# A change to a kernel

A Trainium2 kernel in Tile. Each change is traced through the code before it is run; then its result is given, and at the end why.

## The inputs

From the reference program:

~~~python
kernel_name = 'mk_gnn_preln_d1_gnn_r8_49c34e'
_drawn_inputs = setup_inputs
def setup_inputs(seed: int=0):
    np.random.seed(seed)
    _w = jnp.asarray
    def _rec_inputs():
        import jax
        import jax.numpy as jnp
        _gk = jax.random.key(seed)
        x = -0.000202 + 1 * jax.random.normal(jax.random.fold_in(_gk, 1), (12500, 128), jnp.float32)
        _s = jax.random.randint(jax.random.fold_in(_gk, 2), (200000,), 0, 12500, jnp.int32)
        _d = jax.random.randint(jax.random.fold_in(_gk, 3), (200000,), 0, 12500, jnp.int32)
        _loop = jnp.arange(12500, dtype=jnp.int32)
        src = jnp.concatenate([_s, _d, _loop])
        dst = jnp.concatenate([_d, _s, _loop])
        _o = jnp.argsort(dst, stable=True)
        src = src[_o]
        dst = dst[_o]
        edge_attr_64 = 0.000155561 + 1.00019 * jax.random.normal(jax.random.fold_in(_gk, 11), (412500, 64), jnp.float32)
        return (x, src, dst, edge_attr_64)
    x, src, dst, edge_attr_64 = _rec_inputs()
    def _L0_gnn_setup():
        import jax, jax.numpy as jnp
        import numpy as np
        N_NODES, N_EDGES = (6250, 75000)
        NODE_DIM, EDGE_DIM = (128, 64)
        H, HD = (4, 32)
        key = jax.random.key(seed)
        k = jax.random.split(key, 6)
        node_features = jax.random.normal(k[0], (N_NODES, NODE_DIM), jnp.float32)
        edge_indices = jax.random.randint(k[1], (2, N_EDGES), 0, N_NODES, jnp.int32)
        edge_features = jax.random.normal(k[2], (N_EDGES, EDGE_DIM), jnp.float32)
        W_node = jax.random.normal(k[3], (H * HD, NODE_DIM), jnp.float32) / np.sqrt(NODE_DIM).astype(np.float32)
        W_edge = jax.random.normal(k[4], (H * HD, EDGE_DIM), jnp.float32) / np.sqrt(EDGE_DIM).astype(np.float32)
        a = jax.random.normal(k[5], (H, 3 * HD), jnp.float32)
        return {'node_features': node_features, 'edge_indices': edge_indices, 'edge_features': edge_features, 'W_node': W_node, 'W_edge': W_edge, 'a': a}
    _L0_gnn_all = _L0_gnn_setup()
    _L0_gnn_in = {k: v for k, v in _L0_gnn_all.items() if k in ('W_node', 'W_edge', 'a')}
    del _L0_gnn_all
    return {'x': x, 'src': src, 'dst': dst, 'edge_attr_64': edge_attr_64, 'L0_gnn_W_node': _L0_gnn_in['W_node'], 'L0_gnn_W_edge': _L0_gnn_in['W_edge'], 'L0_gnn_a': _L0_gnn_in['a']}
def setup_inputs(seed=0):
    import zlib
    import numpy as np
    out = dict(_drawn_inputs(seed))
    spreads = {}
    factors = {}
    for name, (base, spread) in spreads.items():
        noise = np.random.default_rng([zlib.crc32(name.encode()), seed]).standard_normal(out[name].shape)
        drawn = base * np.exp(spread * noise) if base else spread * noise
        out[name] = jnp.asarray(drawn.astype(out[name].dtype))
    for name, factor in factors.items():
        out[name] = (out[name] * factor).astype(out[name].dtype)
    return out
~~~

## The kernel

This version passes the check below. Parts that the changes do not touch are left out, as marked.

~~~python
from contextlib import ExitStack
import concourse.bass as bass
import concourse.tile as tile
from concourse import mybir
from concourse.bass import ds
from concourse.masks import make_identity
from concourse._compat import with_exitstack
F32 = mybir.dt.float32
BF16 = mybir.dt.bfloat16
I32 = mybir.dt.int32
U8 = mybir.dt.uint8
AF = mybir.ActivationFunctionType
OP = mybir.AluOpType
AX = mybir.AxisListType
ENG = mybir.EngineType
P = 128
N = 12500
D = 128
E = 412500
K = 64
H = 4
HD = D // H
T = 7
CE = T * P
CT = 2 * T
NCH = -(-E // CE)
LAST = -(-(E - (NCH - 1) * CE) // P)
SB = 4
CB = 2 * SB - 1
NBT = -(-NCH // CB)
ALONE = 4
# ... lines 32 to 34 left out
MB = 2
MC = MB * CB
W = 32
RING = 4
AHEAD = 4
EARLY = 4
NB = -(-N // P)
NQ = NB * (P // W)
GB = 7
XB = 9
LOOSE = 1
XS = 3
R = 2 * SB * H
NQT = P // R
AW = HD + 3
HB = HD + 1
HS = AW + 1
ROW = H * HS
RUN = 256
BUF = max(CE, MC * 2 * AW)
BANKS = 2
BIG = 2.0**100
ROWSEMS = 8
NODE = H * 4
LEVELS = 5
RINGS = 8192
EPS = 1e-5
WQ = 50
COUNTED = 24
# ... lines 64 to 70 stand in the diff
BLOCK = W * 2 * SPAN + ROW
def tiles_of(c):
    return 0 if c >= NCH else T if c < NCH - 1 else LAST
def chunk_of(b):
    return min(b * CB, NCH)
def merges():
    pairs = [(b, b + MB - 1) for b in range(0, NBT - ALONE, MB)]
    return pairs + [(b, b) for b in range(len(pairs) * MB, NBT)]
def merge_of(b):
    return next((i, j) for i, j in merges() if i <= b <= j)
def chunks_of(first, last):
    return chunk_of(last + 1) - chunk_of(first)
def base_of(b):
    return sum(4 * n for _, n, behind in parts() if behind < b)
def parts():
    got, b0 = [], 0
    for n in [GB] * (NB // GB - 1) + [GB - GB // 2, GB // 2]:
        last = (b0 + n) * P + 2 * W
        b = next((b for _, b in merges() if chunk_of(b + 1) * CE * N >= last * E), NBT - 1)
# ... lines 90 to 108 left out
    out: bass.AP,
):
    nc = tc.nc
    NG = -(-NC2 // P)
    const = ctx.enter_context(tc.tile_pool(name="const", bufs=1))
    dram = ctx.enter_context(tc.tile_pool(name="dram", bufs=1, space=bass.MemoryType.DRAM))
    padded = dram.tile([NB * P + 1, ROW], F32, name="table")
    table = padded[:NB * P, :]
# ... lines 117 to 123 stand in the diff
    tsel = const.tile([P, P // W], F32, name="tsel")
    riota = const.tile([P, W], F32, name="riota")
    nc.gpsimd.iota(riota, pattern=[[1, W]], base=0, channel_multiplier=0,
                   allow_small_or_imprecise_dtypes=True)
    eps = const.tile([P, 1], F32, name="eps")
    nc.gpsimd.memset(eps, EPS)
    rcol = const.tile([P, 1], F32, name="rcol")
    pid_c = const.tile([P, 1], I32, name="pid_c")
    nc.gpsimd.iota(pid_c, pattern=[[0, 1]], base=0, channel_multiplier=1)
    floor = const.tile([P, NC2], F32, name="floor")
    acc = const.tile([P, WQ, AW], F32, name="acc")
    wall = const.tile([P, ROW], F32, name="wall")
    fresh = const.tile([P, 1], I32, name="fresh")
    rel = const.tile([P, NBT, CB], F32, name="rel")
    steps = const.tile([P, JW], F32, name="steps")
    nc.gpsimd.iota(steps, pattern=[[1, JW]], base=-int(FAR), channel_multiplier=0,
                   allow_small_or_imprecise_dtypes=True)
    new = const.tile([P, NC2], F32, name="new")
    shared = const.tile([P, NC2], I32, name="shared")
    q0 = shared[0:1, :]
    q_rel = shared[W:W + 1, :]
    least_b = const.tile([1, NBT, CB + 1], I32, name="least_b")
    wa3 = const.tile([P, 2 * SB, R], F32, name="wa3")
    ext = const.tile([P, NG, 3], F32, name="ext")
    bad = const.tile([1, NC2], F32, name="bad")
    left_row = bad[:, :NSC]
    logits = const.tile([P, T, R], F32, name="logits")
    nc.gpsimd.memset(logits, 0.0)
    pen_sb = const.tile([R, 2, CE + 1], F32, name="pen_sb")
    nc.gpsimd.memset(pen_sb, 0.0)
    total = const.tile([1, 1], I32, name="total")
    marks = const.tile([1, 3, NC2], F32, name="marks")
# ... lines 156 to 158 left out
    for b0, n, b in parts():
        c = chunk_of(b + 1)
        if c < NCH:
            nc.gpsimd.memset(lowest[:, c:c + 1], float((b0 + n) * (P // W)))
    for b in range(NBT):
        if b == NBT - 1 or base_of(b + 1) > base_of(b):
            c = chunk_of(b)
            nc.gpsimd.memset(highest[:, c:c + 1], float(base_of(b) + WQ - JW))
# ... lines 167 to 173 stand in the diff
    gate = const.tile([P, 1], F32, name="gate")
    carry_m = const.tile([P, 1], F32, name="carry_m")
    nc.gpsimd.memset(carry_m, 0.0)
    carry = const.tile([P, AW - 1], F32, name="carry")
    nc.gpsimd.memset(carry, 0.0)
    near_sems = [tc.alloc_semaphore(f"near{k}") for k in range(2)]
    near_done = [0, 0]
# ... lines 181 to 187 stand in the diff
    indices = ctx.enter_context(tc.tile_pool(name="indices", bufs=AHEAD))
    opening = ctx.enter_context(tc.tile_pool(name="ring0", bufs=1))
    second = ctx.enter_context(tc.tile_pool(name="ring1", bufs=1))
    def index(b):
        t = indices.tile([P, CB, 2, T], I32, name="ends")
        nc.sync.dma_start(t.rearrange("p q w t -> p (q w t)"), ends[:, chunk_of(b) * 2 * T:(chunk_of(b) + CB) * 2 * T])
        return t
    with (
        tc.manual_schedule(),
        tc.tile_pool(name="prep3", bufs=2) as p3,
        tc.tile_pool(name="prep1", bufs=1) as p1,
        tc.tile_pool(name="prep2", bufs=2) as p2,
        tc.tile_pool(name="prep_ps1", bufs=1, space=bass.MemoryType.PSUM) as pp1,
        tc.tile_pool(name="prep_ps", bufs=2, space=bass.MemoryType.PSUM) as pps,
    ):
# ... lines 203 to 209 left out
        first = p1.tile([P, 1], F32, name="first")
        nc.scalar.activation(first, eps, AF.Sqrt)
# ... lines 212 to 227 left out
        def load_extents():
            for g in range(NG):
                n = min(P, NC2 - g * P)
                dch = p3.tile([P, XB, D], F32, name="xg", bufs=5).rearrange("p b d -> p (b d)")[:, :CE].bitcast(I32)
                nc.sync.dma_start(dch[:n, :], dstc[g * P:g * P + n, :])
                loaded.append(dch)
        def lines():
            t = p3.tile([P, XB, D], F32, name="xg", bufs=5).rearrange("p b d -> p (b d)")
            return t[:, :NC2], t[:, NC2:2 * NC2]
        def extent(g):
            n = min(P, NC2 - g * P)
            dch = loaded[g]
            pen = p3.tile([P, XB, ROW], F32, name="rows", bufs=4).rearrange("p b d -> p (b d)")[:, :CE + 1]
            rise = p3.tile([P, XB, D], F32, name="xg", bufs=5).rearrange("p b d -> p (b d)")[:, :CE - 1].bitcast(I32)
            nc.vector.memset(pen[:, ::CE], -BIG)
# ... lines 243 to 299 left out
        def normalize(u):
            s = u.s
            u.hn = p2.tile([P, XS, D], F32, name="hn", bufs=3)
            for i in range(u.m):
# ... lines 304 to 307 left out
                else:
                    nc.scalar.activation(u.hn[:, i, :], s.x[:, k, :].rearrange("p b d -> p (b d)"), AF.Identity,
                                         scale=s.rstd[:, k], bias=s.shift[:, k])
# ... lines 311 to 335 left out
        def keep_near():
# ... lines 337 to 339 left out
            turned = p1.tile([NB, P, H], F32, name="turned")
# ... lines 341 to 343 left out
        groups, units, measured, rooted = [], [], [], []
# ... lines 345 to 369 left out
        def edge_matrix():
            pe = pp1.tile([P, H], F32, name="pw")
            nc.tensor.matmul(pe, we.rearrange("p s k -> p (s k)"), a_diag[:, 2, :], start=True, stop=True)
            for s in range(2):
                for j in range(CB):
                    c = 2 * j + s
                    at = (j + (j >= SB)) * R + (c if c < CB else c + 1) % (CB + 1) * H
                    if j == CB // 2:
                        at = CB // 2 * R + (c % CB * H + R if s else (CB - 1) * H)
                    nc.vector.tensor_copy(wa3.rearrange("p j r -> p (j r)")[s * K:(s + 1) * K, at:at + H],
                                          pe[s * K:(s + 1) * K, :])
        def chunk_ranges():
# ... lines 382 to 412 left out
            later, last = lines()
# ... lines 414 to 476 left out
    work = stack.enter_context(tc.tile_pool(name="work", bufs=1))
    rings = [opening, second] + [stack.enter_context(tc.tile_pool(name=f"ring{k}", bufs=1)) for k in range(2, RING)]
    ps = stack.enter_context(tc.tile_pool(name="ps", bufs=1, space=bass.MemoryType.PSUM))
    bank = ps.tile([P, 2 * T * R + W + GB * 4], F32, name="exr")
    both_ps = bank[:, :2 * T * R].rearrange("p (w t r) -> p w t r", w=2, t=T)
    ex_ps = both_ps[:, 0, :, :]
    rows_ps = bank[:, 2 * T * R:2 * T * R + W]
    em_ps = bank[:, 2 * T * R + W:]
# ... lines 485 to 487 left out
    one_ps = more_ps[:, 512 - MC * JW:].rearrange("p (b j c) -> p b j c", b=MB, c=CB)
    z_ps = ps.tile([4 * R, CE], F32, name="z")
    sums_ps = ps.tile([P, 4 * RUN], F32, name="pa")
    wide_ps = sums_ps.rearrange("p (g c) -> p g c", g=2)[:, :, :SPAN]
    summed = [0]
    def open_sums():
        summed[0] += 1
        at = summed[0] % 4 * RUN
        return sums_ps[:, at:at + RUN]
    nc.scalar.copy(rows_ps, riota)
    away = work.tile([P, CB * T], I32, name="away")
    pick = work.tile([P, T, CB, W * H // 2], F32, name="pick")
    class Batch:
        pass
    def load(s):
        odd = s.b % 2
        s.eft = work.tile([P, SB, CE], F32, name="eft")
        k0 = (s.c0 + odd) * K
        n = SB - odd
        nc.sync.dma_start(s.eft[:, :n, :], ef[k0:k0 + n * P, :].rearrange("(j p) e -> p j e", p=P))
    def load_near(s):
        _, at = nc.values_load_multi_w_load_instructions(
            least_b[0:1, s.b, :s.chunks], engines=[ENG.SP], min_val=0, max_val=(NB * P - W) * NODE,
# ... lines 511 to 521 stand in the diff
            s.pick = rings[NBT % RING].tile([P, T * CB, ROW], F32, name="hs").rearrange("p i c -> p (i c)")[
# ... lines 523 to 528 stand in the diff
        nc.vector.tensor_tensor(bits_ps, away[:, None, :].to_broadcast([P, LEVELS, CB * T]),
                                power[:, :, None].to_broadcast([P, LEVELS, CB * T]), op=OP.bitwise_and)
        for k in range(LEVELS):
            n = W * H >> (k + 1)
            bit = bits_ps[:, k, :].rearrange("p (q t) -> p t q", t=T)[:, :, :s.chunks]
            if k:
                more = s.pick[:, :, :s.chunks, n:2 * n]
# ... lines 536 to 541 stand in the diff
        s.hs = rings[s.b % RING].tile([P, T * CB, ROW], F32, name="hs")
    def clear_rows(s):
        s.tiles = []
        for t in range(T):
            for q in range(s.chunks):
                if t >= tiles_of(s.c0 + q):
                    nc.vector.memset(s.hs[:, t * CB + q, :], 0.0)
                if t < tiles_of(s.c0 + q):
                    s.tiles.append((t, q))
    def gather(s, behind=None):
        if behind is not None:
            hold = nc.gpsimd.memset(gate, 0.0)
            tc.add_manual_dep(hold.ins, behind.ins.name,
                              mybir.DependencyInfo(mybir.DependencyClass.Sync, mybir.DependencyReason.DATA))
        for t, q in s.tiles:
            load = nc.gpsimd.indirect_dma_start(
                out=s.hs[:, t * CB + q, :], out_offset=None, in_=table[:, :],
                in_offset=bass.IndirectOffsetOnAxis(ap=s.ends[:, q, 0, t:t + 1], axis=0))
            if s.b == NBT - 1 and t >= EARLY:
                by_itself(load, "late", late_sems, late_done, 0)
            else:
                by_itself(load, f"rows{s.b}", row_sems, row_done, s.b % ROWSEMS)
    def by_itself(load, group, sems, done, k):
        load.then_inc(sems[k], 16)
        done[k] += 16
        tc.add_to_no_dep_group(group, load.ins)
# ... lines 568 to 576 stand in the diff
        rows = pens[s.c0:s.c0 + CB, :]
        by_itself(nc.sync.dma_start(s.pen[:CB * H, :], rows[:, None, :].to_broadcast([CB, H, CE + 1])),
                  f"pen{s.b}", pen_sems, pen_done, s.b % 2)
    def own_half(s, product):
        tc.add_to_no_dep_group(f"z{s.b}", product.ins)
        return product
    def on_half(s, step):
        tc.declare_no_dep(step.ins, group=f"z{s.b + 1}", reason="the next batch has other partitions")
        tc.add_manual_dep(step.ins, s.made.ins.name, mybir.DependencyInfo(mybir.DependencyClass.Sync, mybir.DependencyReason.DATA))
    def begin(s):
        at = s.b % 4 * R
        s.z = z_ps[at:at + R, :]
        for part in (slice(0, HALF), slice(HALF, CE)):
            if s.b % 2 == 0:
                own_half(s, nc.tensor.matmul(z_ps[at:at + 2 * R, part], wa3[:, NEXT:NEXT + 2, :].rearrange("p j r -> p (j r)"),
                                             s.eft[:, NEXT, part], start=True, stop=False, skip_group_check=True))
            for j in range(NEXT):
                s.made = own_half(s, nc.tensor.matmul(
                    s.z[:, part], wa3[:, j + s.b % 2 * (SB + 1), :], s.eft[:, j, part],
                    start=False, stop=(j == NEXT - 1), skip_group_check=True))
    def mark(s):
        if s.b < NBT - 1:
            s.hot = work.tile([P, ROUNDS, CB, W], F32, name="hot", bufs=2)
            dk = work.tile([P, T, CB], I32, name="dk")
            nc.vector.tensor_scalar(dk.rearrange("p t q -> p q t"), s.ends[:, :, 1, :], W - 1, None, op0=OP.bitwise_and)
            nc.vector.tensor_tensor(s.hot[:, :ROUNDS - 1, :, :].rearrange("p t q r -> p t (q r)").rearrange(
                                        "p t (q r) -> p t q r", r=W),
                                    rows_ps[:, None, None, :].to_broadcast([P, ROUNDS - 1, CB, W]),
                                    dk[:, ::2, :, None].to_broadcast([P, ROUNDS - 1, CB, W]), op=OP.is_equal)
            nc.vector.tensor_tensor(s.hot[:, ROUNDS - 1, :, :], s.hot[:, ROUNDS - 2, :, :], s.hot[:, 0, :, :], op=OP.subtract)
            nc.vector.tensor_tensor(split_ps, dk[:, 1::2, :], dk[:, 0:T - 1:2, :], op=OP.not_equal)
            return
        s.hot = work.tile([P, SB, CE], F32, name="eft").rearrange("p j e -> p (j e)")[
            :, :T * CB * W].rearrange("p (t q r) -> p t q r", q=CB, r=W)
        dk = work.tile([P, T, CB], I32, name="dk")
        nc.vector.tensor_scalar(dk.rearrange("p t q -> p q t"), s.ends[:, :, 1, :], W - 1, None, op0=OP.bitwise_and)
        nc.vector.tensor_tensor(s.hot.rearrange("p t q r -> p (t q) r"), rows_ps[:, None, :].to_broadcast([P, T * CB, W]),
                                dk.rearrange("p t q -> p (t q)")[:, :, None].to_broadcast([P, T * CB, W]), op=OP.is_equal)
    def weigh(s):
        last = EARLY * CB if s.b == NBT - 1 else T * CB
        s.fence = landed(nc.vector, f"rows{s.b}", row_sems, row_done, s.b % ROWSEMS,
               s.hs[:, :last, :], *([s.ends[:, :, :, :]] if s.b < NBT - 1 else []))
        open_weights(s)
        if s.b < NBT - 1:
            landed(nc.vector, f"pen{s.b}", pen_sems, pen_done, s.b % 2, s.pen)
    def open_weights(s):
        s.zst = work.tile([P, T, R], F32, name="zst")
        s.pair = work.tile([P, 2, BUF], F32, name="a")[:R, :, :CE]
# ... lines 625 to 656 stand in the diff
        else:
# ... lines 658 to 664 stand in the diff
        highest_of(s, t0, t1)
        turn_weights(s, t0, t1)
    spans = ((0, EARLY), (EARLY, T))
    def sum_part(s, t0, t1):
        pa = open_sums()
        got = pa[:, :s.chunks * AW].rearrange("p (q d) -> p d q", d=AW)
        held = [min(tiles_of(s.c0 + q), t1) for q in range(s.chunks)]
        for q in range(s.chunks):
            if held[q] <= t0:
                nc.vector.memset(got[:, :, q], 0.0)
        for q in range(s.chunks):
            if held[q] > t0:
                multiply(s, q, t0, held[q])
                add_up(s, pa, q, t0, held[q])
        return got
    def first_part(s):
        landed(nc.vector, f"pen{s.b}", pen_sems, pen_done, s.b % 2, s.pen)
        nc.vector.memset(s.pen[:, EARLY * P:EARLY * P + 1], -BIG)
        s.breaks = work.tile([P, s.chunks, len(spans)], F32, name="breaks")
        nc.vector.memset(s.breaks, 0.0)
        nc.vector.tensor_copy(s.breaks[:, :, 0], new[:, s.c0:s.c0 + s.chunks])
        weigh(s)
        weigh_part(s, *spans[0])
        s.first = sum_part(s, *spans[0])
    def second_part(s):
# ... lines 690 to 700 stand in the diff
            rows, rows, ex_ps[:, t0:t1, q * H:(q + 1) * H, None].to_broadcast([P, t1 - t0, H, HB]), op=OP.mult)
    def add_up(s, pa, q, t0, t1):
        for t in range(t0, t1):
            for h in range(H):
                scattered[s.b] = nc.tensor.matmul(
                    pa[h * W:(h + 1) * W, q * AW:(q + 1) * AW], s.hot[:, t, q, :],
                    s.hs[:, t * CB + q, h * HS:h * HS + AW],
                    start=(t == t0), stop=(t == t1 - 1), tile_position=(0, h * W))
    def scatter(s):
# ... lines 710 to 732 stand in the diff
                wide_ps[:, g, :], s.hot[:, k, g * NEXT:g * NEXT + SB, :].rearrange("p q r -> p (q r)"),
                flat[:, at:at + SPAN], start=start, stop=(k == ROUNDS - 1))
            tc.declare_no_dep(scattered[s.b].ins, s.fence, reason="DVE's products are behind that wait")
# ... lines 736 to 748 stand in the diff
                at = g * (SPAN - HALFROW) + h * HS
                by_itself(nc.scalar.dma_start(turned[h * W:(h + 1) * W, q, :],
# ... lines 751 to 765 stand in the diff
        nc.vector.tensor_tensor(first, heads[0], heads[1], op=OP.subtract)
        nc.vector.tensor_scalar(first, first, 0.0, float(WQ - JW), op0=OP.max, op1=OP.min)
    def shift_sums(n, done, engine):
        keep = min(WQ - 4 * n, NQ - 4 * done)
        nc.vector.tensor_copy(acc[:, :keep, :], acc[:, 4 * n:4 * n + keep, :])
        engine.memset(acc[:, keep:, :], 0.0)
    def columns(b, k):
        _, got = nc.values_load_multi_w_load_instructions(
# ... lines 774 to 780 stand in the diff
        flat = (AW - 1) * (n + 1)
        ended = c0 + count == NCH
# ... lines 783 to 790 stand in the diff
        nc.vector.tensor_scalar(mc[:, :n], m, 0.0, None, op0=OP.max)
        nc.vector.tensor_tensor_scan(run[:, 1:n + 1], breaks, mc[:, :n], run[:, 0:1],
                                     op0=OP.add, op1=OP.max)
        if not ended:
            nc.vector.tensor_copy(carry_m, run[:, n:n + 1])
        dif = work.tile([P, 2, MC], F32, name="dif")
        nc.vector.tensor_tensor(dif[:, 1, :n], m, run[:, 1:n + 1], op=OP.subtract)
        nc.vector.tensor_tensor(dif[:, 0, :n], run[:, 0:n], run[:, 1:n + 1], op=OP.subtract)
        nc.vector.tensor_tensor(dif[:, 0, :n], dif[:, 0, :n], breaks, op=OP.add)
        nc.vector.tensor_scalar(f[:, HD + 1, 1:n + 1], breaks, 1.0 / BIG, 1.0, op0=OP.mult, op1=OP.add)
# ... lines 801 to 817 stand in the diff
        put = up[:, :JW * AW].rearrange("p (j d) -> p j d", d=AW)
        for i, v in enumerate(got):
            spread_out = work.tile([P, 2, BUF], F32, name="a").rearrange("p w c -> p (w c)")[
                :, :JW * AW * each].rearrange("p (j d c) -> p j d c", j=JW, d=AW)
            ends_of = val[:, :, step + i * CB * step:1 + (i * CB + each) * step:step]
            nc.vector.tensor_tensor(spread_out, ends_of[:, None, :, :].to_broadcast([P, JW, AW, each]),
                                    one[:, i, :, None, :each].to_broadcast([P, JW, AW, each]), op=OP.mult)
            nc.vector.tensor_reduce(put, spread_out, AX.X, OP.add)
            sums = acc[:, ds(v, JW), :]
            nc.vector.tensor_tensor(sums, sums, put, op=OP.add)
# ... lines 828 to 838 left out
    def add_windows(row):
        both = work.tile([1, NC2], F32, name="both")
        nc.vector.tensor_tensor(both, row, bad, op=OP.add)
        late_f = work.tile([1, 1], F32, name="late_f")
        nc.vector.tensor_reduce(late_f, both, AX.X, OP.add)
        nc.vector.tensor_copy(both, row)
        by_step = both.rearrange("p (s c) -> p s c", c=2)
# ... lines 846 to 848 left out
        nc.vector.tensor_reduce(sum_f, left_row, AX.X, OP.add)
        nc.vector.tensor_tensor(both, q0, lowest, op=OP.is_lt)
        more_f = work.tile([1, 1], F32, name="more_f")
        nc.vector.tensor_reduce(more_f, both, AX.X, OP.add)
        nc.vector.tensor_tensor(late_f, late_f, more_f, op=OP.add)
        nc.vector.tensor_tensor(both[:, :NCH], q0[:, :NCH], highest[:, :NCH], op=OP.is_gt)
        nc.vector.tensor_reduce(more_f, both[:, :NCH], AX.X, OP.add)
        nc.vector.tensor_tensor(late_f, late_f, more_f, op=OP.add)
        nc.vector.tensor_scalar(late_f, late_f, 1.0, None, op0=OP.min)
        nc.vector.tensor_tensor(total, late_f, sum_f, op=OP.mult)
    held_x = {}
    def by_head(what, b0, n, h):
        return what[b0 * P:b0 * P + n * W, h * HD:(h + 1) * HD].rearrange("(q i) d -> i q d", i=W)
    def of_part(b0, n):
        return min(4 * n, (N - b0 * P) // W), max(0, min(4 * n * W, N - b0 * P) % W)
    def load_part(pool, b0, n, xg=None):
        full, left = of_part(b0, n)
        if xg is None:
            xg = pool.tile([P, GB * 4, HD], F32, name="xg")
        if full < 4 * n:
            nc.vector.memset(xg[:, full:4 * n, :], 0.0)
        for h in range(H):
            nc.sync.dma_start(xg[h * W:(h + 1) * W, :full, :], by_head(x, b0, full, h))
            if left:
                nc.sync.dma_start(xg[h * W:h * W + left, full, :], x[N - left:N, h * HD:(h + 1) * HD])
        return xg
    def finish(pool, em, b0, n, sums):
        full, left = of_part(b0, n)
        xg = held_x.pop(b0, None)
        if xg is None:
            xg = load_part(pool, b0, n)
        em = em[:, :n * 4]
        nc.scalar.activation(em, sums[:, :, AW - 1], AF.Exp, scale=-1.0)
        rest = pool.tile([P, GB * 4], F32, name="rest")[:, :n * 4]
        nc.vector.tensor_scalar(rest, sums[:, :, HD + 1], -1.0, float(E), op0=OP.mult, op1=OP.add)
        nc.vector.tensor_tensor(em, em, rest, op=OP.mult)
        nc.vector.tensor_tensor(em, em, sums[:, :, HD], op=OP.add)
        nc.vector.reciprocal(em, em)
        wgt = pool.tile([P, 2, BUF], F32, name="a").rearrange("p w c -> p (w c)")[:, :GB * 4 * HD].rearrange("p (q d) -> p q d", d=HD)
        nc.vector.tensor_tensor(wgt[:, :n * 4, :], sums[:, :, :HD], em[:, :, None].to_broadcast([P, n * 4, HD]),
                                op=OP.mult)
        part = xg[:, :n * 4, :]
        nc.vector.tensor_tensor(part, part, wgt[:, :n * 4, :], op=OP.add)
        def store():
            for h in range(H):
                engine = nc.scalar if h % 2 else nc.sync
                engine.dma_start(by_head(out, b0, full, h), xg[h * W:(h + 1) * W, :full, :])
                if left:
                    engine.dma_start(out[N - left:N, h * HD:(h + 1) * HD], xg[h * W:h * W + left, full, :])
        return store
    batches = {}
    def batch(b):
        if b not in batches:
            s = batches[b] = Batch()
            s.b = b
            s.hs = None
            s.c0 = chunk_of(b)
            s.chunks = chunk_of(b + 1) - s.c0
        return batches[b]
    stores = []
    def close(s):
        first, last = merge_of(s.b)
        if s.b != last:
            return
        merge(first, chunk_of(first), chunks_of(first, last), *merged.pop(first))
        for b0, n, behind in parts():
            if behind == last:
                at = 4 * b0 - base_of(last)
                stores.append(finish(work, em_ps, b0, n, acc[:, at:at + 4 * n, :]))
        if last < NBT - 1 and base_of(last + 1) > base_of(last):
            shift_sums((base_of(last + 1) - base_of(last)) // 4, base_of(last + 1) // 4,
                       nc.gpsimd if last == NBT - 2 else nc.vector)
    with tc.manual_schedule():
        for k in range(AHEAD):
            batch(k).ends = early[k]
        for k in range(3):
            open_rows(batch(k))
        for k in range(2):
# ... lines 927 to 932 stand in the diff
        load(batch(1))
        spread(batch(0))
        choose(batch(0))
        begin(batch(1))
        for b in range(NBT - 1):
            s = batch(b)
            batches.pop(b - 3, None)
# ... lines 940 to 946 stand in the diff
                for b0, n, behind in parts():
                    if behind == k and not held_x:
                        held_x[b0] = load_part(work, b0, n)
            if b:
                gather(batch(b + 1), scattered.get(b + 1 - RING))
            if b + 2 < NBT:
# ... lines 953 to 958 stand in the diff
                mark(batch(b + 1))
            weigh(s)
# ... lines 961 to 989 stand in the diff
            if b + 2 < NBT:
                begin(batch(b + 2))
            if b == COUNTED:
                add_windows(count_windows())
            if b == 1:
                nc.scalar.copy(acc.rearrange("p q d -> p (q d)"), carry_m.to_broadcast([P, WQ * AW]))
                near_columns()
            if soon:
# ... lines 998 to 1004 stand in the diff
        s = batch(NBT - 1)
        for store in stores:
            store()
        stores.clear()
        kept = rings[(NBT - 2) % RING].tile([P, T * CB, ROW], F32, name="hs").rearrange("p i c -> p (i c)")[
            :, :GB * D].rearrange("p (q d) -> p q d", d=HD)
        for b0, n, behind in parts():
            if behind == s.b:
                held_x[b0] = load_part(work, b0, n, kept)
        merged[s.b] = second_part(s)
# ... lines 1015 to 1017 left out
    work = stack.enter_context(tc.tile_pool(name="rest", bufs=1))
    ps = stack.enter_context(tc.tile_pool(name="rest_ps", bufs=1, space=bass.MemoryType.PSUM))
    everything = work.tile([P, NQ * AW], F32, name="everything")
    full = everything.rearrange("p (q d) -> p q d", d=AW)
    def window():
# ... lines 1023 to 1026 left out
        nc.vector.memset(neg_big, -BIG)
# ... lines 1028 to 1032 left out
        nc.sync.dma_start(tn, near.rearrange("(b p) h -> p b h", p=P))
# ... lines 1034 to 1046 left out
        nc.vector.scalar_tensor_tensor(hit, left_row, 0.0, down, op0=OP.is_gt, op1=OP.mult)
        first = work.tile([1, 1], F32, name="first")
        nc.vector.tensor_reduce(first, hit, AX.X, OP.max)
        sel = work.tile([1, NSC], F32, name="sel")
        nc.vector.tensor_scalar(sel, down, first, None, op0=OP.is_equal)
# ... lines 1052 to 1067 left out
        nc.vector.tensor_scalar(none, first, 0.0, 1e6, op0=OP.is_equal, op1=OP.mult)
# ... lines 1069 to 1079 left out
        eft = work.tile([P, CE], F32, name="eft")
# ... lines 1081 to 1087 left out
        hs = work.tile([P, CT, ROW], F32, name="hs")
# ... lines 1089 to 1101 left out
        nc.vector.tensor_scalar(far, rel, float(W), float(W), op0=OP.is_ge, op1=OP.mult)
        nc.vector.tensor_scalar(rel, rel, 0.0, float(W), op0=OP.is_lt, op1=OP.mult)
# ... lines 1104 to 1121 left out
        pen = work.tile([P, CT, W], F32, name="pen")
        nc.scalar.activation(pen, hot, AF.Identity, scale=BIG, bias=neg_big)
        pz = ps.tile([P, CE], F32, name="pz2")
        for part in (slice(0, HALF), slice(HALF, CE)):
# ... lines 1126 to 1136 left out
        groups = [(c, f, w, u) for c in range(2) for f, w, u in groups_of(T)]
# ... lines 1138 to 1181 left out
        att = work.tile([P, CT, H], F32, name="att")
        nc.vector.tensor_tensor(att, pe[:, :CT, :H], z, op=OP.add)
        nc.vector.scalar_tensor_tensor(att, att, 0.2, att, op0=OP.mult, op1=OP.max)
        nc.vector.tensor_tensor(att, att, pe[:, :CT, H:], op=OP.subtract)
        nc.vector.tensor_scalar(att, att, 0.0, None, op0=OP.min)
# ... lines 1187 to 1204 left out
        for c in range(2):
            sums = full[:, ds(q[c], 2), :AW - 1]
# ... lines 1207 to 1230 left out
def kernel(x, src, dst, edge_attr_64, L0_gnn_W_node, L0_gnn_W_edge, L0_gnn_a):
# ... lines 1232 to 1241 left out
    def listed(side_by_side):
        both = np.stack([v.reshape(NC2, T, P) for v in (s, d)], axis=1)
# ... lines 1244 to 1266 left out
~~~

## The check

Each version is built for the chip and then run in the instruction-level simulator with its race detector on. The run must end, and the outputs must be finite and agree with the reference within bounds. A version can fail by a data race, a semaphore race, a deadlock, NaN or inf, wrong values, a read of memory that it has not written, or a refusal by the build. The simulator fills memory that was never written with NaN and refuses most reads of bytes that still belong to an earlier tile. Tile gives a tile its slot at its first write; tiles of one tag take their slots in the order in which the code first writes them, while other ready work may be reordered; a deadlock over slots is found when the kernel is built.

## Change 1, to the kernel above

~~~diff
--- before.py
+++ after.py
@@ -64,7 +64,6 @@
 JW = 8
 FAR = 64.0
 ROUNDS = 5
-PAIRS = ((0, 2), (2, 4), (4, T))
 NEXT = 3
 HALFROW = 2 * HS
 SPAN = NEXT * ROW + HALFROW
@@ -117,7 +116,7 @@
     near = dram.tile([NB * P, H], F32, name="near")
     near_b = near.bitcast(U8).rearrange("n c -> (n c)")
     pens = dram.tile([NC2, CE + 1], F32, name="pens")
-    wide = dram.tile([SB * BLOCK], F32, name="wide")
+    wides = [dram.tile([SB * BLOCK], F32, name=f"wide{k}") for k in range(4)]
     ident = const.tile([P, P], F32, name="ident")
     make_identity(nc, ident)
     rsame = const.tile([P, W], F32, name="rsame")
@@ -167,7 +166,7 @@
     for at in sorted({base_of(b) for b in range(NBT)}):
         of = [b for b in range(NBT) if base_of(b) == at]
         nc.gpsimd.memset(bases[:, chunk_of(of[0]):chunk_of(of[-1] + 1)], float(at))
-    lw = const.tile([P, CB, W * H], F32, name="lw")
+    lws = const.tile([P, 2, CB, W * H], F32, name="lws")
     power = const.tile([P, LEVELS], I32, name="power")
     for k in range(LEVELS):
         nc.vector.memset(power[:, k:k + 1], W >> (k + 1))
@@ -181,7 +180,7 @@
     late_sems, late_done = [tc.alloc_semaphore("late")], [0]
     pen_sems = [tc.alloc_semaphore(f"pen{k}") for k in range(2)]
     pen_done = [0, 0]
-    wide_sems, wide_done = [tc.alloc_semaphore("wide")], [0]
+    wide_sems, wide_done = [tc.alloc_semaphore(f"wide{k}") for k in range(2)], [0, 0]
     turn_sems, turn_done = [tc.alloc_semaphore("turned")], [0]
     row_sems = [tc.alloc_semaphore(f"rows{k}") for k in range(ROWSEMS)]
     row_done = [0] * ROWSEMS
@@ -511,11 +510,12 @@
             skip_runtime_bounds_check_because="a dst is at most N, and N + W at most NB * P")
         for i, v in enumerate(at):
             by_itself(nc.sync.dma_start(
-                lw[:, i, :].bitcast(U8),
+                lws[:, s.b % 2, i, :].bitcast(U8),
                 near_b[ds(v, W * NODE)].rearrange("(o c) -> o c", o=1).to_broadcast([P, W * NODE])),
                 f"near{s.b}", near_sems, near_done, s.b % 2)
     def spread(s):
-        landed(nc.scalar, f"near{s.b}", near_sems, near_done, s.b % 2, lw[:, :, :])
+        lw = lws[:, s.b % 2]
+        landed(nc.scalar, f"near{s.b}", near_sems, near_done, s.b % 2, lw)
         n = W * H // 2
         s.pick = pick
         if s.b == NBT - 1:
@@ -523,6 +523,7 @@
                 :, :T * CB * n].rearrange("p (t q k) -> p t q k", t=T, q=CB)
         nc.scalar.copy(s.pick[:, :, :s.chunks, :], lw[:, None, :s.chunks, :n].to_broadcast([P, T, s.chunks, n]))
     def choose(s):
+        lw = lws[:, s.b % 2]
         nc.vector.tensor_tensor(
             away.rearrange("p (q t) -> p q t", t=T), s.ends[:, :, 1, :],
             floor[:, s.c0:s.c0 + CB, None].to_broadcast([P, CB, T]), op=OP.subtract)
@@ -536,6 +537,10 @@
             else:
                 more = lw[:, None, :s.chunks, n:].to_broadcast([P, T, s.chunks, n])
             nc.vector.copy_predicated(s.pick[:, :, :s.chunks, :n], bit[:, :, :, None].to_broadcast([P, T, s.chunks, n]), more)
+        s.picked = s.pick[:, :, :, :H]
+        if s.b < NBT - 1:
+            s.picked = work.tile([P, T, CB, H], F32, name="picked")
+            nc.scalar.copy(s.picked, s.pick[:, :, :, :H])
     def open_rows(s):
         if s.hs is not None:
             return
@@ -568,9 +573,10 @@
         tc.no_tile_sem_insts.add(load.ins.name)
     def landed(engine, group, sems, done, k, *what):
         wait = engine.wait_ge(sems[k], done[k], synchronizes=[engine.lower_ap(w) for w in what])
-        if what:
-            tc.declare_no_dep(wait.ins, group=group, reason="the semaphore counts these loads")
-        tc.declare_fence(wait.ins, group=group)
+        for each in group if isinstance(group, list) else [group]:
+            if what:
+                tc.declare_no_dep(wait.ins, group=each, reason="the semaphore counts these loads")
+            tc.declare_fence(wait.ins, group=each)
         return wait.ins
     def load_pen(s):
         s.pen = pen_sb[:, s.b % 2, :]
@@ -625,32 +631,34 @@
         s.up = ps.tile([P, BANKS * 512], F32, name="up")[:R, :CE]
         s.both = work.tile([P, 2, T, R], F32, name="both")
     def grouped(s, what, g, t0, t1):
-        order = "r w (t g i) -> r w g t i" if s.b == NBT - 1 else "r w (g i t) -> r w g t i"
-        return what.rearrange(order, g=NQT, i=R)[:, :, g, t0:t1, :]
+        order = "r (t g i) -> r g t i" if s.b == NBT - 1 else "r (g i t) -> r g t i"
+        return what.rearrange(order, g=NQT, i=R)[:, g, t0:t1, :]
     def own_of(s, t0, t1):
         return s.hs.rearrange("p (t q) (h k) -> p t q h k", t=T, h=H)[:, t0:t1, :s.chunks, :, AW - 1]
     def add_ends(s, t0, t1):
         nc.vector.tensor_tensor(logits[:, t0:t1, :s.chunks * H].rearrange("p t (q h) -> p t q h", h=H),
-                                own_of(s, t0, t1), s.pick[:, t0:t1, :s.chunks, :H], op=OP.add)
+                                own_of(s, t0, t1), s.picked[:, t0:t1, :s.chunks, :], op=OP.add)
         nc.vector.transpose(s.zst[:, t0:t1, :].rearrange("p t i -> p (t i)"),
                             logits[:, t0:t1, :].rearrange("p t i -> p (t i)"))
-        for g in range(NQT):
-            nc.scalar.copy(grouped(s, s.pair[:, 0:1, :], g, t0, t1)[:, 0], s.zst[g * R:(g + 1) * R, t0:t1, :])
     def highest_of(s, t0, t1):
         up, both = s.up, s.both
         att, m = s.pair[:, 0, :], s.pair[:, 1, :]
         e0, e1 = t0 * P, t1 * P
         z = s.z[:, e0:e1]
-        on_half(s, nc.vector.tensor_tensor(up[:, e0:e1], z, att[:, e0:e1], op=OP.add))
+        for g in range(NQT):
+            on_half(s, nc.vector.tensor_tensor(grouped(s, up, g, t0, t1), grouped(s, s.z, g, t0, t1),
+                                               s.zst[g * R:(g + 1) * R, t0:t1, :], op=OP.add))
         nc.vector.tensor_scalar(att[:, e0:e1], up[:, e0:e1], 0.2, None, op0=OP.mult)
         on_half(s, nc.vector.tensor_tensor(z, up[:, e0:e1], att[:, e0:e1], op=OP.max))
         on_half(s, nc.vector.tensor_tensor_scan(up[:, e0:e1], s.pen[:, e0:e1], z, 0.0, op0=OP.add, op1=OP.max))
         mp = m[:, e0:e1]
         nc.vector.tensor_tensor_scan(mp[:, ::-1], s.pen[:, e1:e0:-1], up[:, e0:e1][:, ::-1], 0.0, op0=OP.add, op1=OP.max)
         on_half(s, nc.vector.tensor_tensor(att[:, e0:e1], z, mp, op=OP.subtract))
-        nc.vector.scalar_tensor_tensor(mp, s.pen[:, e0 + 1:e1 + 1], -1.0 / BIG, up[:, e0:e1], op0=OP.mult, op1=OP.mult)
         for g in range(NQT):
-            nc.scalar.copy(both[g * R:(g + 1) * R, :, t0:t1, :], grouped(s, s.pair, g, t0, t1))
+            nc.scalar.activation(both[g * R:(g + 1) * R, 0, t0:t1, :], grouped(s, att, g, t0, t1), AF.Exp)
+        for g in range(NQT):
+            nc.vector.scalar_tensor_tensor(both[g * R:(g + 1) * R, 1, t0:t1, :], grouped(s, s.pen[:, 1:], g, t0, t1), -1.0 / BIG,
+                                           grouped(s, up, g, t0, t1), op0=OP.mult, op1=OP.mult)
     def turn_weights(s, t0, t1):
         if t1 - t0 == T:
             nc.vector.transpose(both_ps.rearrange("p w t r -> p (w t r)"), s.both.rearrange("p w t r -> p (w t r)"))
@@ -658,7 +666,6 @@
             for w in range(2):
                 nc.vector.transpose(both_ps[:, w, t0:t1, :].rearrange("p t r -> p (t r)"),
                                     s.both[:, w, t0:t1, :].rearrange("p t r -> p (t r)"))
-        nc.scalar.activation(ex_ps[:, t0:t1, :], ex_ps[:, t0:t1, :], AF.Exp)
         nc.vector.tensor_copy(own_of(s, t0, t1), both_ps[:, 1, t0:t1, :s.chunks * H].rearrange("p t (q h) -> p t q h", h=H))
     def weigh_part(s, t0, t1):
         add_ends(s, t0, t1)
@@ -690,11 +697,11 @@
         landed(nc.vector, "late", late_sems, late_done, 0, s.hs[:, EARLY * CB:, :], s.ends[:, :, :, :])
         open_weights(s)
         weigh_part(s, *spans[1])
-        r = work.tile([P, AW * (MC + 1)], F32, name="r")
-        r = r[:, :AW * (len(spans) * s.chunks + 1)].rearrange("p (d c) -> p d c", d=AW)
-        nc.scalar.copy(r[:, :, 1::len(spans)], s.first)
-        nc.scalar.copy(r[:, :, 2::len(spans)], sum_part(s, *spans[1]))
-        return r, s.breaks
+        turned = work.tile([P, MC, AW], F32, name="turned", bufs=2)
+        by_part = turned[:, :len(spans) * s.chunks, :].rearrange("p (q k) d -> p k d q", k=len(spans))
+        nc.scalar.copy(by_part[:, 0], s.first)
+        nc.scalar.copy(by_part[:, 1], sum_part(s, *spans[1]))
+        return turned, s.breaks
     def multiply(s, q, t0, t1):
         rows = s.hs.rearrange("p (t q) (h k) -> p q t h k", q=CB, h=H)[:, q, t0:t1, :, :HB]
         nc.vector.tensor_tensor(
@@ -710,23 +717,24 @@
         flat = s.hs.rearrange("p i c -> p (i c)")
         blocks = flat.rearrange("p (t x k) -> p t x k", t=T, k=HS)
         tiles = flat.rearrange("p (t c) -> p t c", t=T)
-        for t0, t1 in PAIRS:
+        for t0, t1 in ((T - 1, T), (0, T - 1)):
             rows = blocks[:, t0:t1, :, :HB]
             nc.vector.tensor_tensor(
                 rows, rows, ex_ps[:, t0:t1, :CB * H, None].to_broadcast([P, t1 - t0, CB * H, HB]), op=OP.mult)
-            if t0:
-                add_to(s, t0 - 2, t0 // 2 - 1, t0 == 2)
             if t1 == T:
-                add_to(s, T - 1, ROUNDS - 2)
-            nc.vector.tensor_tensor(tiles[:, t0, :], tiles[:, t0, :], tiles[:, t0 + 1, :], op=OP.add)
-        add_to(s, t0, ROUNDS - 3)
+                add_to(s, T - 1, ROUNDS - 2, True)
+        pairs = flat[:, :(T - 1) * CB * ROW].rearrange("p (k j c) -> p k c j", j=2, c=CB * ROW)
+        two = pick.rearrange("p t q k -> p (t q k)")
+        nc.vector.tensor_reduce(two[:, :T // 2 * CB * ROW].rearrange("p (k c) -> p k c", k=T // 2), pairs, AX.X, OP.add)
+        for k in range(T // 2):
+            add_to(s, k, k, of=two)
         odd = s.hs.rearrange("p (t q) c -> p t q c", t=T)[:, 1::2, :, :]
         nc.vector.tensor_tensor(odd, odd, split_ps[:, :, :, None].to_broadcast([P, T // 2, CB, ROW]), op=OP.mult)
-        for k in range(1, T // 2):
-            nc.vector.tensor_tensor(tiles[:, 1, :], tiles[:, 1, :], tiles[:, 2 * k + 1, :], op=OP.add)
-        add_to(s, 1, ROUNDS - 1)
-    def add_to(s, t, k, start=False):
-        flat = s.hs.rearrange("p i c -> p (i c)")
+        seconds = flat.rearrange("p (t c) -> p c t", t=T)[:, :, 1::2]
+        nc.vector.tensor_reduce(tiles[:, 0, :], seconds, AX.X, OP.add)
+        add_to(s, 0, ROUNDS - 1)
+    def add_to(s, t, k, start=False, of=None):
+        flat = s.hs.rearrange("p i c -> p (i c)") if of is None else of
         for g in range(2):
             at = (t * CB + g * NEXT) * ROW + g * HALFROW
             scattered[s.b] = nc.tensor.matmul(
@@ -736,13 +744,17 @@
     def pass_on(s):
         s.stage = work.tile([P, 2, SPAN], F32, name="stage")
         nc.scalar.copy(s.stage, wide_ps)
-        by_itself(nc.scalar.dma_start(wide[:P * 2 * SPAN].rearrange("(p k) -> p k", p=P),
-                                      s.stage.rearrange("p g c -> p (g c)")), f"wide{s.b}", wide_sems, wide_done, 0)
+        by_itself(nc.scalar.dma_start(wides[s.b % 4][:P * 2 * SPAN].rearrange("(p k) -> p k", p=P),
+                                      s.stage.rearrange("p g c -> p (g c)")), f"wide{s.b}", wide_sems, wide_done, s.b % 2)
+    def written(s):
+        landed(nc.scalar, f"wide{s.b}", wide_sems, wide_done, s.b % 2)
     def turn_sums(s):
-        landed(nc.scalar, f"wide{s.b}", wide_sems, wide_done, 0)
-        turned = work.tile([P, CB, AW], F32, name="turned")
-        s.sums = turned.rearrange("p q d -> p d q")
-        blocks = wide.rearrange("(q m) -> q m", q=SB)[:, :W * 2 * SPAN].rearrange("q (i k) -> i q k", i=W)
+        first, last = merge_of(s.b)
+        if s.b == first:
+            merged[first] = work.tile([P, MC, AW], F32, name="turned", bufs=2), None
+        at = s.c0 - chunk_of(first)
+        turned = merged[first][0][:, at:at + CB, :]
+        blocks = wides[s.b % 4].rearrange("(q m) -> q m", q=SB)[:, :W * 2 * SPAN].rearrange("q (i k) -> i q k", i=W)
         for h in range(H):
             cut = SB if h < H // 2 else NEXT
             for g, q in ((0, slice(0, cut)), (1, slice(cut, CB))):
@@ -751,15 +763,6 @@
                                               blocks[:, q.start - g * NEXT:q.stop - g * NEXT, at:at + AW]),
                           f"turned{s.b}", turn_sems, turn_done, 0)
     merged, scattered = {}, {}
-    def collect(s):
-        first, last = merge_of(s.b)
-        if s.b == first:
-            n = chunks_of(first, last)
-            r = work.tile([P, AW * (MC + 1)], F32, name="r")
-            merged[first] = r[:, :AW * (n + 1)].rearrange("p (d c) -> p d c", d=AW),
-        landed(nc.scalar, f"turned{s.b}", turn_sems, turn_done, 0)
-        at = 1 + s.c0 - chunk_of(first)
-        nc.scalar.copy(merged[first][0][:, :, at:at + CB], s.sums)
     def near_columns():
         first = q_rel[:, :NBT]
         heads = [row[:, :NBT * CB].rearrange("o (b c) -> o b c", c=CB)[:, :, 0] for row in (q0, bases)]
@@ -774,7 +777,10 @@
             q_rel[0:1, b:b + k], engines=[ENG.DVE], min_val=0, max_val=WQ - JW,
             skip_runtime_bounds_check_because="near_columns keeps them from 0 to WQ - JW")
         return got
-    def merge(b0, c0, count, r, breaks=None):
+    def merge(b0, c0, count, turned, breaks=None):
+        if breaks is None:
+            groups = [f"turned{b}" for b in range(b0, merge_of(b0)[1] + 1)]
+            landed(nc.vector, groups, turn_sems, turn_done, 0, turned)
         n = count if breaks is None else 2 * count
         step = n // count
         breaks = new[:, c0:c0 + n] if breaks is None else breaks.rearrange("p c k -> p (c k)")
@@ -783,8 +789,10 @@
         up = ps.tile([P, BANKS * 512], F32, name="up")
         f = up[:, :flat].rearrange("p (d c) -> p d c", d=AW - 1)
         nc.vector.memset(f[:, :, 0], 0.0)
-        m = r[:, AW - 1, 1:n + 1]
-        val = work.tile([P, CE], F32, name="up")[:, :AW * (n + 1)].rearrange("p (d c) -> p d c", d=AW)
+        r = work.tile([P, (AW - 1) * (MC + 1)], F32, name="r")[:, :flat].rearrange("p (d c) -> p d c", d=AW - 1)
+        got_sums = turned[:, :n, :].rearrange("p c d -> p d c")
+        m = got_sums[:, AW - 1, :]
+        val = work.tile([P, AW * (MC + 1)], F32, name="val")[:, :AW * (n + 1)].rearrange("p (d c) -> p d c", d=AW)
         run = val[:, AW - 1, :]
         nc.vector.tensor_copy(run[:, 0:1], carry_m)
         mc = work.tile([P, MC], F32, name="mc")
@@ -801,17 +809,17 @@
         scale = up[:, BANKS * 512 - MC:]
         nc.scalar.activation(scale[:, :n], dif[:, 1, :n], AF.Exp)
         nc.scalar.activation(f[:, :HD + 1, 1:n + 1], dif[:, 0, None, :n].to_broadcast([P, HD + 1, n]), AF.Exp)
-        nc.vector.tensor_copy(r[:, :AW - 1, 0], carry)
+        nc.vector.tensor_copy(r[:, :, 0], carry)
+        nc.vector.tensor_copy(r[:, HD + 1, 1:], got_sums[:, HD + 1, :])
         blocks = -(-count // CB)
         each = min(CB, count)
         one = one_ps
         nc.vector.tensor_tensor(one[:, :blocks, :, :each], steps[:, None, :, None].to_broadcast([P, blocks, JW, each]),
                                 rel[:, b0:b0 + blocks, None, :each].to_broadcast([P, blocks, JW, each]), op=OP.is_equal)
         got = columns(b0, blocks)
-        part = r[:, :HD + 1, 1:n + 1]
-        nc.vector.tensor_tensor(part, part, scale[:, None, :n].to_broadcast([P, HD + 1, n]), op=OP.mult)
+        nc.vector.tensor_tensor(r[:, :HD + 1, 1:], got_sums[:, :HD + 1, :], scale[:, None, :n].to_broadcast([P, HD + 1, n]), op=OP.mult)
         nc.vector.tensor_tensor_scan(val[:, :AW - 1, :].rearrange("p d c -> p (d c)"), f.rearrange("p d c -> p (d c)"),
-                                     r[:, :AW - 1, :].rearrange("p d c -> p (d c)"), 0.0,
+                                     r.rearrange("p d c -> p (d c)"), 0.0,
                                      op0=OP.mult, op1=OP.add)
         if not ended:
             nc.vector.tensor_copy(carry, val[:, :AW - 1, n])
@@ -927,6 +935,7 @@
             clear_rows(batch(k))
             gather(batch(k))
         load_near(batch(0))
+        load_near(batch(1))
         load_pen(batch(0))
         load(batch(0))
         begin(batch(0))
@@ -940,7 +949,6 @@
             soon = b >= NBT - ALONE
             if AHEAD <= b + 3 < NBT:
                 batch(b + 3).ends = index(b + 3)
-            load_near(batch(b + 1))
             load_pen(batch(b + 1))
             due = [k for k in ((b - 1,) if soon else (b - 2,)) if k >= 0 and k < NBT - ALONE and merge_of(k)[1] == k]
             for k in due:
@@ -953,6 +961,7 @@
                 load(batch(b + 2))
             if b + 2 < NBT:
                 open_rows(batch(b + 2))
+                load_near(batch(b + 2))
             if b == NBT - 2:
                 spread(batch(b + 1))
                 choose(batch(b + 1))
@@ -961,29 +970,33 @@
             add_ends(s, 0, T)
             if b < NBT - 2:
                 spread(batch(b + 1))
-                mark(s)
             highest_of(s, 0, T)
             for store in stores:
                 store()
             stores.clear()
             if b < NBT - 2:
                 choose(batch(b + 1))
+                mark(s)
             turn_weights(s, 0, T)
+            if 2 <= b <= NBT - ALONE:
+                written(batch(b - 2))
             if 1 <= b <= NBT - ALONE:
                 pass_on(batch(b - 1))
             scatter(s)
-            if 1 <= b <= NBT - ALONE:
+            if 2 <= b <= NBT - ALONE:
+                turn_sums(batch(b - 2))
+            if b == NBT - ALONE:
+                written(batch(b - 1))
                 turn_sums(batch(b - 1))
             if 2 <= b < NBT - ALONE:
                 close(batch(b - 2))
-            if 1 <= b <= NBT - ALONE:
-                collect(batch(b - 1))
             if b == NBT - ALONE:
                 close(batch(b - 1))
             if soon:
                 pass_on(s)
                 if b == NBT - 2:
                     first_part(batch(b + 1))
+                written(s)
                 turn_sums(s)
             if b == NBT - 3:
                 mark(batch(b + 1))
@@ -998,7 +1011,6 @@
                 for b0, n, behind in parts():
                     if behind == b and not held_x:
                         held_x[b0] = load_part(work, b0, n)
-                collect(s)
                 close(s)
             if b + 2 < NBT:
                 clear_rows(batch(b + 2))
~~~

### Trace

1. Inventory, in diff order.
   - `PAIRS` goes.
   - DRAM `wide` becomes four `wides`. `lw` becomes `lws` with two halves. `wide_sems` grows to two.
   - `load_near`, `spread` and `choose` use half `s.b % 2`. `choose` adds `s.picked`, tag "picked".
   - `landed` accepts a list of groups.
   - `grouped` loses an axis. `add_ends` loses its ACT copies. `highest_of` adds `zst` per quadrant, applies Exp before the transpose and writes `both`. `turn_weights` loses Exp.
   - `second_part` returns `turned`.
   - `scatter` uses reduces, with `pick` as scratch.
   - `pass_on`, `written` and `turn_sums` split the DRAM trip. `collect` goes.
   - `merge` waits on DVE and reads `turned`, with new "r" and "val".
   - The main loop issues near loads one batch earlier, moves `mark`, and turns sums one batch later.

2. Constants: AW=35, HS=36, ROW=144, SPAN=504. NCH=461, NBT=66, and the last batch has 6 chunks. MC=14, and merges are 31 pairs followed by 62 to 65 alone.

3. Near loads. Can `load_near(b+2)` overwrite a half still in use, or meet an earlier wait?
   - Batches 0 and 1 are loaded up front. Trip 0 loads batch 2 into half 0, which `spread(0)` and `choose(0)` read earlier in the program.
   - The write therefore waits for those ACT and DVE reads, and they stand behind the wait on `near_sems[0]` at 112.
   - Trip 0's `spread(1)` waits on `near_sems[1]`, which only batch 1 has raised.
   - Trip 63 loads batch 65 into half 1, whose last reader is `choose(63)` in trip 62. Trip 64 loads nothing and `spread(65)` finds the right count. The order holds.

4. `picked`. All CB chunks of `pick` are copied. Batches below 65 all have 7 chunks, so every byte is written. There is one slot: `add_ends(b)` reads it before `choose(b+1)` writes it. Batch 65 keeps a view of its ring tile instead.

5. `highest_of` operands. Could the four adds read two PSUM tensors, or two SBUF tensors in different quadrants? The inputs are `s.z` (PSUM) and `zst[g*R:]` (SBUF), with `up` in PSUM as output. The final product reads `s.pen[:, 1:]` (SBUF) and `up` (PSUM) and writes `both[g*R:]`. Each has one input per memory. The Trainium skill's PSUM page allows one PSUM tensor input and its vector-engine page puts the hang on two SBUF inputs, so neither applies. `grouped` on `pen[:, 1:]` takes element e+1, as the old slice did.

6. Exp moved before the transpose. `att = z - mp`, and the reverse scan takes the maximum with a value at least z, so Exp stays at or below 1. Unused rows have pen 0 or -BIG and finite z. Transposing afterwards gives the same numbers. `own_of` still receives half 1, not exponentiated.

7. `scatter` arithmetic.
   - The first pass multiplies tile 6, and `add_to(s, 6, 3, True)` opens both 504-column regions. Next, tiles 0 to 5 are multiplied.
   - The pair reduce reads 6·1008 floats and writes 3·1008=3024 into `pick`, which has 7·7·64=3136. The highest PE read ends at (14+3)·144+72+504=3024.
   - `hot` rounds 0, 1, 2 belong to tiles 0, 2, 4 and match `add_to(s, k, k, of=two)`.
   - The masked odd tiles 1, 3, 5 reduce into tile 0, whose original was already consumed. Round 4 closes with stop. The old code formed the same sums.

8. Does `pick` still hold batch b+1's rows when `scatter(b)` overwrites it? `choose(b+1)` copied them to `picked` on ACT earlier, and that read is tracked before the DVE write. The next `spread` writes `pick` on ACT after the PE reads, a tracked dependency. The waived edge names only `s.fence`, whose operands are `hs` and `ends`. The scratch use stands.

9. `mark(s)` after `choose(b+1)`: `split_ps` is still written before `scatter(s)`. The definitions of `bits_ps` and `split_ps` are left out. The old order ran mark, choose, scatter, so an overlap would already have failed.

10. Wide trip.
   - Trip 2: `written(0)` waits `wide_sems[0]` at 16, `pass_on(1)` raises sem 1, then `turn_sums(0)` reads `wides[0]`.
   - Trip 3: `written(1)`, then `pass_on(2)` raises sem 0, behind the earlier wait on the same ACT queue.
   - `stage` has one slot, and each refill follows the `written` of the previous DMA. Trip 62 has written(60), pass_on(61), written(61), then pass_on(62) and written(62).
   - `wides[b%4]` is reused after batch b-4's turn DMAs. Their fence lies in a merge from an earlier trip: `pass_on(4)` in trip 5 follows the trip 3 merge of 0 and 1.

11. The turn semaphore is now waited on by DVE, while ACT issues the DMAs. Could later turn DMAs fill the count early?
   - In trip 3, `close(1)` waits for the total of batches 0 and 1.
   - The next turn DMAs, batch 2 in trip 4, follow `pass_on(3)` on ACT. Its DMA needs the completed stage copy.
   - That copy stands behind trip 4's Exp activations, which need DVE results later than the DVE wait. The Trainium skill's PSUM page gives ScalarE and VectorE strict FIFO queues.
   - Tightest is trip 62: `close(61)` waits, and `turn_sums(62)` follows in the same trip. Merge's ACT Exps need `dif`, computed after the wait. The stage copy for 62 follows them, and `written(62)` waits for the DMA that reads it. The count cannot be met early.

12. `turned` slots. Pair 0 opens in trip 2 and closes in trip 3. Pair 1 opens in trip 4, so two slots suffice. Lone batches 62 to 64 fill 7 of 14 chunks, and merge reads only `turned[:, :n, :]`. The wait names the whole tile in `synchronizes`, which is not a data read in the printed code.

13. `merge` shapes. `r` is 34·15=510 floats with column 0 from `carry`. Plane HD+1 is copied and the other 33 are scaled, so all 34 are written. `val` needs 525 floats and has 525. `scale` starts at 1010, past `f`. Final batch: n=12, and `by_part` fills even and odd columns for all 35 planes.

14. Space. Growth: lws 3584, turned 2976, picked 800, less r 64 and val 1472, giving 5824 bytes. Padded printed tiles afterwards: constants 42336, indices 1664, rings 112896, work about 63904, together about 220800. The old total, about 214976, already exceeds 208 KiB and was accepted, so the scratch must be smaller. `RINGS = 8192` would give about 221,000 and leave about 200 bytes, but the line using it is left out. This is the one open risk.

15. Weighing. Every traced value, slot and wait closes. The riskiest new access is the DVE wait on `turn_sems` beside ACT-issued DMAs, closed by the stage copy behind DVE-fed activations. Tight SBUF space is the remaining doubt. The forecast is a pass.

Verdict before the run: it passes the check (chance of passing: 77 in 100).

### Result

The version passed the check. It also gave the right result on a Trainium2 chip.

## Why change 1 passed

A near version deadlocked:

~~~text
DeadlockException: Deadlock detected!
Tile stage_2140 (needed by I-2141, InstTensorCopy from kernel.py::740) is waiting for a slot of tag 'stage' (without tag= or offset=, a tile's tag is its name) of pool 'work' (bufs=1); all of that tag's slots are held by stage_1896.
Tile eft_2327 (needed by I-2328, InstDMACopy from kernel.py::506) is waiting for a slot of tag 'eft' (without tag= or offset=, a tile's tag is its name) of pool 'work' (bufs=1); all of that tag's slots are held by eft_2073.
If the tiles on a line above must be live at the same time, raise bufs= for their tag or give some of them another tag.
  line 1264, in kernel: with tile.TileContext(nc) as tc:
~~~

From that version to this one (the hunks that bear on the fault; 4 others are left out):

~~~diff
--- before.py
+++ after.py
@@ -741,6 +747,7 @@
         by_itself(nc.scalar.dma_start(wides[s.b % 4][:P * 2 * SPAN].rearrange("(p k) -> p k", p=P),
                                       s.stage.rearrange("p g c -> p (g c)")), f"wide{s.b}", wide_sems, wide_done, s.b % 2)
+    def written(s):
+        landed(nc.scalar, f"wide{s.b}", wide_sems, wide_done, s.b % 2)
     def turn_sums(s):
-        landed(nc.scalar, f"wide{s.b}", wide_sems, wide_done, s.b % 2)
         first, last = merge_of(s.b)
         if s.b == first:
@@ -972,4 +979,6 @@
                 mark(s)
             turn_weights(s, 0, T)
+            if 2 <= b <= NBT - ALONE:
+                written(batch(b - 2))
             if 1 <= b <= NBT - ALONE:
                 pass_on(batch(b - 1))
@@ -978,4 +987,5 @@
                 turn_sums(batch(b - 2))
             if b == NBT - ALONE:
+                written(batch(b - 1))
                 turn_sums(batch(b - 1))
             if 2 <= b < NBT - ALONE:
@@ -987,4 +997,5 @@
                 if b == NBT - 2:
                     first_part(batch(b + 1))
+                written(s)
                 turn_sums(s)
             if b == NBT - 3:
~~~

The easiest place to break was the single slot of `stage`. `pass_on(batch(b - 1))` needs a new `stage` tile. The previous tile is read by a DMA sent through `by_itself`, which the code fences with `landed` on `wide_sems`.

In this version, `written(batch(b - 2))` stands before `pass_on(batch(b - 1))`. In trip 2 the order is `written(0)`, `pass_on(1)`, then `turn_sums(0)`. In trip 62 `written(batch(b - 1))` also precedes `pass_on(s)`.

In the near version that `landed` call was the first line of `turn_sums`, behind the next `pass_on` in code order. The message names `stage_2140`, needed by an `InstTensorCopy`, waiting for the slot held by `stage_1896`. The message gives line 740, and the first hunk starts at line 741 with the `by_itself` line that follows the copy, so this is `nc.scalar.copy(s.stage, wide_ps)`, with the releasing fence after it in code order. The `eft` line is likely a consequence, since later work stands behind the blocked copy.

The deciding rule is that, under `tc.manual_schedule()`, a one-slot tile's closing fence must come before the next tile's first write when both stand on the same engine. It comes from the code order and the message. The `picked` and reduce hunks do not touch this slot.

The trace in hindsight. The forecast was right. Step 10 decided it: "each refill follows the `written` of the previous DMA" holds in trips 2, 3 and 62. It did not spell out that the opposite order is a build deadlock, and step 15 ranked the `turn_sems` wait as riskier.

The recount agrees: 3024 of 3136 floats in `pick`, 5824 bytes of growth, and about 220800 in total.

Steps 9 and 14 rest on left-out lines, and step 12 on how the builder treats `synchronizes`. The pass settles that the space sufficed and that the wait over the half-filled `turned` tile is accepted. The chip run gave the right result too.

To carry over. When a change under `tc.manual_schedule()` delays a wait past the next batch's work, check for each one-slot tile read by a hand-counted DMA that the fence on that DMA still precedes the next tile's first write in code order.
